# A change to a kernel

A Trainium2 kernel in raw Bass. Each change is traced through the code before it is run; then its result is given, and at the end why.

## The inputs

The reference program's inputs, by name, type and shape:

~~~text
x: float32 [1250, 512]
src: int32 [40000]
dst: int32 [40000]
edge_attr_20: float32 [40000, 20]
edge_attr_3: float32 [40000, 3]
edge_weight: float32 [40000]
L0_gnn_W1: float32 [512, 512]
L0_gnn_b1: float32 [512]
L0_gnn_W2: float32 [512, 512]
L0_gnn_b2: float32 [512]
L1_gnn_W_self1: float32 [512, 512]
L1_gnn_W_neigh1: float32 [512, 512]
L1_gnn_b1: float32 [512]
L1_gnn_W_self2: float32 [512, 512]
L1_gnn_W_neigh2: float32 [512, 512]
L1_gnn_b2: float32 [512]
L2_gnn_W: float32 [512, 512]
L2_gnn_bias: float32 [512]
L3_gnn_W_in2f_s: float32 [128, 128]
L3_gnn_W_in2f_v: float32 [128, 128]
L3_gnn_Wf1: float32 [20, 128]
L3_gnn_bf1: float32 [128]
L3_gnn_Wf2: float32 [128, 768]
L3_gnn_bf2: float32 [768]
L3_gnn_W1_s: float32 [256, 128]
L3_gnn_W1_v: float32 [256, 128]
L3_gnn_W2_s: float32 [128, 128]
L3_gnn_W2_v: float32 [128, 128]
~~~

## The kernel

This version passes the check below. Parts that the changes do not touch are left out, as marked.

~~~python
import math
from contextlib import ExitStack
import numpy as np
import concourse.bass as bass
from concourse import mybir
P = 128
N, D, E = 1250, 512, 40000
NT = (N + P - 1) // P
TAIL = N - (NT - 1) * P
KT = D // P
PIECES = [(0, 512), (512, 512), (1024, N - 1024)]
EP, EJ = 125, 320
PARTS = 2
PJ = EJ // PARTS
LJ = 32
SRC = PARTS
BUCKETS = [NT * NT] * PARTS + [NT]
COL0 = [h * PJ for h in range(PARTS)] + [0]
COLS = [PJ] * PARTS + [EJ]
QUANT_LOG2 = [7] * PARTS + [9]
LOTS_PER_BANK = [4] * PARTS + [16]
AB = 4
PART_CHUNKS = 2 * AB * math.ceil((E // PARTS + NT * NT * (P - 1)) // P / (2 * AB))
PAIR_CHUNKS = PARTS * PART_CHUNKS
GROUP = 4
GROUPS = (E + NT * (GROUP * P - 1)) // (GROUP * P)
GROUPS += GROUPS % 2
SRC_CHUNKS = GROUPS * GROUP
CHUNKS = [PART_CHUNKS] * PARTS + [SRC_CHUNKS]
SLOTS = [PART_CHUNKS] * PARTS + [GROUPS]
PAIR_COLS, SRC_COLS = 4, 32
STAGED = 4
BURST = 8
FILL = 44
assert SRC_CHUNKS % FILL == 0
C_ONE, C_Y, C_R, C_SRC, C_DST = 20, 21, 24, 25, 26
ATT = 21
SIDE = C_DST - ATT
PRODUCTS = 6
AW_COLS = (NT - 1) * N + NT * P
MSG = 8 * P
Y0 = float(1.0 / np.sqrt(4.0 * np.pi))
Y1_SCALE = float(np.sqrt(3.0 / (4.0 * np.pi)))
EPS = 1e-5
STAGES = [("l0_xT", NT), ("l0_up", NT), ("l0_agg", 12), ("l0_down", NT),
          ("l1_xT", NT), ("deg", 3), ("l1a_agg", 12), ("l1a_out", NT),
          ("l1b_xT", NT), ("l1b_agg", 12), ("l1b_out", NT),
          ("l2_xT", NT), ("l2_h", NT), ("l2_agg", NT), ("l3_xT", NT), ("l3_z", NT)]
NB = 8
def build(nc, x, src, dst, edge_attr_20, edge_attr_3, edge_weight,
          l0_w1, l0_b1, l0_w2, l0_b2, l1_ws1, l1_wn1, l1_b1, l1_ws2, l1_wn2, l1_b2,
          l2_w, l2_b, w_in_s, w_in_v, wf1, bf1, wf2, bf2, w1_s, w1_v, w2_s, w2_v, out):
    f32, bf16, i32, u32 = mybir.dt.float32, mybir.dt.bfloat16, mybir.dt.int32, mybir.dt.uint32
    ALU, ACT, AX = mybir.AluOpType, mybir.ActivationFunctionType, mybir.AxisListType
    ds = bass.ds
    pair_tables = [nc.dram_tensor(f"pair_table{h}", [P * PART_CHUNKS, PAIR_COLS], f32, kind="Internal").ap() for h in range(PARTS)]
    src_table = nc.dram_tensor("src_table", [P * SRC_CHUNKS, SRC_COLS], f32, kind="Internal").ap()
    records = nc.dram_tensor("records", [EP, EJ * SRC_COLS], f32, kind="Internal").ap()
    z_table = nc.dram_tensor("z_table", [N, D], f32, kind="Internal").ap()
    ctx = ExitStack()
    with ctx:
        def sb(name, shape, dt=f32):
            return ctx.enter_context(nc.sbuf_tensor(name, shape, dt))
        def sem(name):
            return ctx.enter_context(nc.semaphore(name))
        adj_t = sb("adj_t", [P, 2 * AW_COLS])
        adj = adj_t[:, :].rearrange("p (k n) -> p k n", k=2)
        dense = sb("dense", [P, NT * D + 2 * KT * N])
        xb = dense[:, 0:NT * D].rearrange("p (t n) -> p t n", t=NT)
        T1 = dense[:, NT * D:NT * D + KT * N].rearrange("p (k n) -> p k n", k=KT)
        T2 = dense[:, NT * D + KT * N:NT * D + 2 * KT * N].rearrange("p (k n) -> p k n", k=KT)
        xa_t = sb("xa", [P, NT * D])
        xa = xa_t[:, :].rearrange("p (t n) -> p t n", t=NT)
        wring = sb("wring", [P, 2, KT, D])
        shared = sb("shared", [P, N + D])
        PAIR_AT = 7168
        pair_sb = dense[:, PAIR_AT:PAIR_AT + PAIR_CHUNKS * PAIR_COLS].rearrange("p (h c) -> p h c", h=PARTS)
        rdeg = shared[:, 0:N]
        bias_sb = shared[:, N:N + D]
        iota = sb("iota", [P, P])
        ident = sb("ident", [P, P])
        onesb = sb("onesb", [P, P], bf16)
        trib = sb("trib", [P, P], bf16)
        tri2 = sb("tri2", [LJ, 2 * LJ], bf16)
        ident2 = sb("ident2", [2 * LJ, LJ], bf16)
        iotab = sb("iotab", [P, P], bf16)
        window = sb("window", [P, 2 * LJ], bf16)
        ones_f = sb("ones_f", [P, P])
        pcol = sb("pcol", [P, 1])
        ybuf = sb("ybuf", [P, D])
        pair_rows = dense[:, 14592:14592 + EJ].bitcast(i32)
        src_rows = sb("src_rows", [P, EJ], i32)[:, :]
        pair_offs = ybuf[0:1, 0:PAIR_CHUNKS].bitcast(i32)
        src_offs = sb("src_offs", [1, P], i32)[:, :]
        rows_i = [pair_rows[:, h * PJ:(h + 1) * PJ] for h in range(PARTS)] + [src_rows]
        offs = [pair_offs[:, h * PART_CHUNKS:(h + 1) * PART_CHUNKS] for h in range(PARTS)] + [src_offs]
        b1col = sb("b1col", [P, KT])
        lnt = sb("lnt", [P, 12])
        at = [0]
        def carve(parts, n, dt=f32):
            words = n if dt != bf16 else (n + 1) // 2
            v = adj_t[0:parts, at[0]:at[0] + words]
            at[0] += words
            return v if dt == f32 else v.bitcast(dt)
        ind = [carve(EP, COLS[k] * BUCKETS[k], bf16).rearrange("p (j b) -> p j b", b=BUCKETS[k]) for k in range(PARTS + 1)]
        src_i, dst_i, tmp_i, tmp2_i = [carve(EP, EJ, i32) for _ in range(4)]
        src_tile, dst_tile, tmp_f, weight_f = [carve(EP, EJ) for _ in range(4)]
        pair_key = carve(EP, EJ)
        keys = [pair_key[:, h * PJ:(h + 1) * PJ] for h in range(PARTS)] + [src_tile]
        pos_f = carve(EP, EJ)
        sq = ind[1][:, :, :].rearrange("p a b -> p (a b)")[:, 0:2 * 3 * EJ].bitcast(f32).rearrange("p (j i) -> p j i", i=3)
        xyz = carve(EP, 3 * EJ).rearrange("p (j i) -> p j i", i=3)
        prod_w = max(LOTS_PER_BANK[k] * BUCKETS[k] for k in range(PARTS + 1))
        prod = [dense[0:EP, 13952:13952 + prod_w], carve(EP, prod_w)]
        cnt_col = prod[1][0:LJ, 0:COLS[SRC] // LJ * NT]
        cnt_w = [COLS[k] // LJ * BUCKETS[k] for k in range(PARTS + 1)]
        zeros_w = carve(P, max(cnt_w), bf16)
        cnt_sb = [carve(LJ, w, bf16) for w in cnt_w]
        rest_i = carve(P, max(cnt_w), i32)
        base_i = carve(P, max(cnt_w), i32)
        base_parts = carve(P, max(cnt_w), bf16)
        nch_i, end_c, start_c, step_w, cmp_w, nch_f = [carve(P, BUCKETS[0], i32 if k == 0 else f32) for k in range(6)]
        offcol = carve(P, 4)
        chunk_no = carve(P, 4)
        fill = dense[:, 12928:12928 + PART_CHUNKS * PAIR_COLS]
        assert at[0] <= 2 * AW_COLS
        rec0 = dense[0:EP, 0:EJ * SRC_COLS].rearrange("p (j w) -> p j w", w=SRC_COLS)
        pair_rec = dense[0:EP, EJ * SRC_COLS:EJ * (SRC_COLS + PAIR_COLS)].rearrange("p (j w) -> p j w", w=PAIR_COLS)
        attr_half = wring[0:EP, :, :, :].rearrange("p a b c -> p (a b c)")[:, 0:EJ // 2 * 20].rearrange("p (j w) -> p j w", w=20)
        fill32 = dense[:, EJ * (SRC_COLS + PAIR_COLS):EJ * (SRC_COLS + PAIR_COLS) + FILL * SRC_COLS].rearrange("p (c w) -> p c w", w=SRC_COLS)
        st_idx = sb("st_idx", [P, 2, STAGED], i32)
        st_rec = sb("st_rec", [P, 2, 4 * SRC_COLS])
        sel_b = dense[:, 0:2 * AB * P].bitcast(bf16).rearrange("p (c k n) -> p c k n", k=2, n=P)
        sel_f = dense[:, 2 * AB * P:6 * AB * P].rearrange("p (c k n) -> p c k n", k=2, n=P)
        assert KT * N <= PJ * BUCKETS[0] // 2
        xT0 = adj_t[:, 0:KT * N].rearrange("p (k n) -> p k n", k=KT)
        at[0] = 0
        agg = carve(P, NT * MSG)
        zg = carve(P, 2 * GROUP * D).rearrange("p (s c n) -> p s c n", s=2, c=GROUP)
        recg = carve(P, 2 * GROUP * SRC_COLS).rearrange("p (s c w) -> p s c w", s=2, c=GROUP)
        side = carve(P, 2 * GROUP * SIDE).rearrange("p (s c w) -> p s c w", s=2, c=GROUP)
        dsti = carve(P, 2 * GROUP, i32).rearrange("p (s c) -> p s c", s=2)
        msg = carve(P, GROUP * (MSG + P)).rearrange("p (c n) -> p c n", c=GROUP)
        hT = carve(P, 2 * D).rearrange("p (s n) -> p s n", s=2)
        att = carve(P, 2 * GROUP * PRODUCTS * ATT, bf16).rearrange("p (s c k w) -> p s c k w", s=2, c=GROUP, k=PRODUCTS)
        att_rest = carve(P, GROUP * ATT).rearrange("p (c w) -> p c w", c=GROUP)
        fT = carve(PRODUCTS * ATT, 2 * D, bf16).rearrange("p (s n) -> p s n", s=2)
        identb = carve(P, P, bf16)
        sp = carve(P, D)
        vy = carve(P, GROUP * P).rearrange("p (c n) -> p c n", c=GROUP)
        oh = carve(P, GROUP * P).rearrange("p (c n) -> p c n", c=GROUP)
        aT = carve(P, 2 * MSG).rearrange("p (s m n) -> p s m n", s=2, m=8)
        svT = T1[:, 1, 0:2 * D].rearrange("p (s n) -> p s n", s=2)
        assert at[0] <= 2 * AW_COLS
        wl = wring[:, :, :, :].rearrange("p a b c -> p (a b c)")
        wl_at = [0]
        def wcarve(parts, n, dt=f32):
            words = n if dt != bf16 else n // 2
            v = wl[0:parts, wl_at[0]:wl_at[0] + words]
            wl_at[0] += words
            return v if dt == f32 else v.bitcast(dt)
        in_w = wcarve(P, 2 * P).rearrange("p (k n) -> p k n", k=2)
        w1s = wcarve(P, 2 * P).rearrange("p (k n) -> p k n", k=2)
# ... lines 164 to 177 left out
        ps = [ctx.enter_context(nc.psum_tensor(f"ps{i}", [P, 512], f32)) for i in range(6)]
        ps67 = ctx.enter_context(nc.psum_tensor("ps67", [P, 1024], f32))
        bank = [ps[i][:, :] for i in range(6)] + [ps67[:, 0:512], ps67[:, 512:1024]]
# ... lines 181 to 205 left out
        pair_in = [sem(f"pair_in{h}") for h in range(PARTS)]
# ... lines 207 to 213 left out
        sel_ready = sem("sel_ready")
        selw_ready = sem("selw_ready")
        blk_done, blk_added = sem("blk_done"), sem("blk_added")
# ... lines 217 to 237 left out
        def wait_alone(eng, s, value):
            eng.wait_ge(s, value).then_inc(tick, 1)
        class Chain:
            def __init__(self, eng, s):
                self.eng, self.s, self.n = eng, s, 0
            def __call__(self, ins):
                self.n += 1
                ins.then_inc(self.s, 1)
                self.eng.wait_ge(self.s, self.n)
# ... lines 247 to 252 left out
        def rows_of(t):
            return P if t < NT - 1 else TAIL
        PAIR_SCATTERED = 16 * PJ // 2
        SRC_SCATTERED = 16 * EJ // 2
        AB_IT = PAIR_CHUNKS // (2 * AB)
        PART_IT = AB_IT // PARTS
# ... lines 259 to 262 left out
        def _(sp_eng):
# ... lines 264 to 279 left out
            sp_eng.dma_start(xa[0:TAIL, NT - 1, :], x[(NT - 1) * P:N, :]).then_inc(x_in, 16)
            sp_eng.dma_start(b1col[:, :], l0_b1.rearrange("(m p) -> p m", p=P), allow_slow_non_contiguous=True).then_inc(b1_in, 16)
            ring = [(l0_w1, None), (l0_w2, None), (l1_ws1, "l0_agg"), (l1_wn1, "l0_down"),
                    (l1_ws2, "l1a_out"), (l1_wn2, "l1a_out"), (l2_w, "l1b_out")]
            sp_eng.wait_ge(attr_used, 2)
            biases = {1: (l0_b2, None), 3: (l1_b1, "l0_down"), 5: (l1_b2, "l1a_out"), 6: (l2_b, "l1b_out")}
            for q, (w, after) in enumerate(ring):
# ... lines 287 to 289 left out
                if q == 1:
# ... lines 291 to 293 left out
                    for h in range(PARTS):
                        for k in range(2):
                            sp_eng.wait_ge(pair_scat[h][k], PAIR_SCATTERED)
                        sp_eng.dma_start(pair_sb[:, h, :], pair_tables[h].rearrange("(p c) w -> p (c w)", p=P)).then_inc(pair_in[h], 16)
                    sp_eng.wait_ge(blk_added, PAIR_CHUNKS)
                    sp_eng.dma_start(xb[:, 0:NT - 1, :], x[0:(NT - 1) * P, :].rearrange("(t p) n -> p t n", p=P)).then_inc(x_again, 16)
                    sp_eng.dma_start(xb[0:TAIL, NT - 1, :], x[(NT - 1) * P:N, :]).then_inc(x_again, 16)
# ... lines 301 to 316 left out
            def load_group(i, s):
                g = 2 * i + s
                if not isinstance(i, int) or i > 0:
                    wait_alone(sp_eng, att_step, 4 * (g - 1))
                    wait_alone(sp_eng, side_ready, g - 1)
                    wait_alone(sp_eng, dsti_ready, g - 1)
                sp_eng.dma_start(recg[:, s, :, :].rearrange("p c w -> p (c w)"),
                                 tsrc[:, ds(g * (GROUP * SRC_COLS), GROUP * SRC_COLS)]).then_inc(rec_in[s], 16)
            for k in range(2):
                sp_eng.wait_ge(src_scat[k], SRC_SCATTERED)
# ... lines 327 to 333 left out
        def _(pool):
# ... lines 335 to 345 left out
            for h in range(2):
                link(g.tensor_scalar(tri2[:, h * LJ:(h + 1) * LJ], iota[0:LJ, 0:LJ], pcol[0:LJ, :], None, ALU.is_gt))
                link(g.tensor_copy(ident2[h * LJ:(h + 1) * LJ, :], ident[h * LJ:(h + 1) * LJ, h * LJ:(h + 1) * LJ]))
            g.tensor_copy(iotab[:, :], iota[:, :]).then_inc(consts, 1)
            link(g.memset(fill, 0.0))
            fv = fill.rearrange("p (c w) -> p c w", w=PAIR_COLS)
# ... lines 352 to 369 left out
            def stage(i, k):
                j = i * (2 * STAGED) + k * STAGED
                pool.dma_start(st_rec[0:EP, k, :], records[:, ds(j * SRC_COLS, STAGED * SRC_COLS)]).then_inc(st_load[k], 16)
                g.tensor_copy(st_idx[0:EP, k, :], rows_i[SRC][0:EP, ds(j, STAGED)]).then_inc(staged, 1)
            def scatter(i, k):
                wait_alone(pool, staged, 2 * i + k + 1)
                wait_alone(pool, st_load[k], 16 * (i + 1))
                for c in range(STAGED):
                    g.indirect_dma_start(out=src_table, out_offset=bass.IndirectOffsetOnAxis(ap=st_idx[0:EP, k, c:c + 1].bitcast(u32), axis=0),
                                         in_=st_rec[0:EP, k, c * SRC_COLS:(c + 1) * SRC_COLS], in_offset=None).then_inc(src_scat[k], 16)
            def turn(i):
                for k in range(2):
                    if not isinstance(i, int) or i > 0:
                        wait_alone(pool, src_scat[k], 16 * STAGED * i)
                    stage(i, k)
                    scatter(i, k)
# ... lines 386 to 390 left out
            def split(i, s):
                gi = 2 * i + s
                if not (isinstance(gi, int) and gi < 2):
                    wait_alone(pool, fT_done, gi - 1)
                x, parts = recg[:, s, :, 0:ATT], att[:, s, :, :, :]
                g.tensor_copy(parts[:, :, 0:3, :], x.unsqueeze(2).to_broadcast([P, GROUP, 3, ATT])).then_inc(att_step, 1)
                wait_alone(pool, att_step, 4 * gi + 1)
                g.tensor_tensor(att_rest, x, parts[:, :, 0, :], ALU.subtract).then_inc(att_step, 1)
                wait_alone(pool, att_step, 4 * gi + 2)
                g.tensor_copy(parts[:, :, 3:5, :], att_rest.unsqueeze(2).to_broadcast([P, GROUP, 2, ATT])).then_inc(att_step, 1)
                wait_alone(pool, att_step, 4 * gi + 3)
                g.tensor_tensor(parts[:, :, 5, :], att_rest, parts[:, :, 3, :], ALU.subtract).then_inc(att_step, 1)
            def gather(i, s, c):
                gi = 2 * i + s
# ... lines 405 to 418 left out
                g.indirect_dma_start(out=zg[:, s, c, :], out_offset=None, in_=z_table,
                                     in_offset=bass.IndirectOffsetOnAxis(ap=dsti[:, s, c:c + 1].bitcast(u32), axis=0)).then_inc(z_in[s][c], 16)
            def group(i, s, tail=False):
                nxt = (i, 1) if s == 0 else (i + 1, 0)
                for c in range(GROUP):
                    if c < 2:
                        gather(i, s, c + 2)
                    elif not tail:
                        gather(*nxt, c - 2)
# ... lines 428 to 439 left out
        def _(pe):
            mm = nc.tensor.matmul
            def bank_for(name, k):
                n = first[name] + k
                if n >= NB:
                    before, kb = place[n - NB]
                    pe.wait_ge(done[before], kb + 1)
                return bank[n % NB]
            def agg_T(name, feats, ready, k_of):
                for m in range(KT):
                    for q, (c0, w) in enumerate(PIECES):
# ... lines 451 to 456 left out
                        if name == "l0_agg":
                            tiles = [t for t in range(NT) if c0 <= t * P < c0 + w]
                            for t in tiles:
                                r = rows_of(t)
                                last = mm(b[:, t * P - c0:t * P - c0 + r], feats[:, t, m * P:(m + 1) * P], ident[:, 0:r],
                                          start=False, stop=t == tiles[-1])
                        last.then_inc(full, 1)
            def transposed(name, feats, ready):
                for t in range(NT):
                    b, r = bank_for(name, t), rows_of(t)
                    if ready is not None:
                        pe.wait_ge(ready, t + 1)
                    for m in range(KT):
                        last = nc.tensor.transpose(b[:, m * P:m * P + r], feats[0:r, t, m * P:(m + 1) * P], ident[0:r, 0:r])
                    last.then_inc(full, 1)
            def rows_product(name, parts):
                for t in range(NT):
                    b, r = bank_for(name, t), rows_of(t)
                    for a, (lhs, w) in enumerate(parts):
                        for k in range(KT):
                            last = mm(b[0:r, :], lhs[:, k, t * P:t * P + r], w[:, k, :], start=a == 0 and k == 0,
                                      stop=a == len(parts) - 1 and k == KT - 1)
                    last.then_inc(full, 1)
            def sort(s):
                B, L, LT = BUCKETS[s], LOTS_PER_BANK[s], COLS[s] // LJ
                W = LT * B
                if s != SRC:
                    if s:
                        pe.wait_ge(offs_out, s)
                    mm(bank[0][0:LJ, 0:W], zeros_w[0:EP, 0:LJ], zeros_w[0:EP, 0:W], start=True, stop=False)
                    for t in range(LT):
                        pe.wait_ge(ind_ready[s], t + 1)
                        for j in range(LJ):
                            mm(bank[0][0:LJ, t * B:(t + 1) * B], window[0:EP, LJ - 1 - j:2 * LJ - 1 - j],
                               ind[s][:, t * LJ + j, :], start=False, stop=False)
                    mm(bank[0][0:LJ, 0:W], zeros_w[0:EP, 0:LJ], zeros_w[0:EP, 0:W], start=False, stop=True).then_inc(cnt_done[s], 1)
                pe.wait_ge(cnt_sb_ready[s], 1)
                for t in range(LT):
                    for t2 in range(t + 1):
                        lhs = tri2[:, :] if t2 == t else onesb[0:LJ, 0:2 * LJ]
                        mm(bank[1][0:2 * LJ, t * B:(t + 1) * B], lhs, cnt_sb[s][:, t2 * B:(t2 + 1) * B],
                           start=t2 == 0, stop=t2 == t)
                for t in range(LT):
                    last = mm(bank[2][:, 0:B], onesb[0:LJ, :], cnt_sb[s][:, t * B:(t + 1) * B], start=t == 0, stop=t == LT - 1)
                last.then_inc(base_done[s], 1)
                pe.wait_ge(base_ready[s], 2)
                if s == SRC:
                    pe.wait_ge(ind_ready[s], 1)
                for n in range(COLS[s] // L):
                    b = 4 + n % 2
                    if n >= 2:
                        pe.wait_ge(pos_read[s], n - 1)
                    t, j = n * L // LJ, n * L % LJ
                    mm(bank[b][0:EP, 0:L * B], trib[0:EP, 0:EP],
                       ind[s][:, n * L:(n + 1) * L, :].rearrange("p a b -> p (a b)"), start=True, stop=False)
                    for c in range(L):
                        col = ident2[:, j + c:j + c + 1].to_broadcast([2 * LJ, EP])
                        last = mm(bank[b][0:EP, c * B:(c + 1) * B], col, base_parts[0:2 * LJ, t * B:(t + 1) * B], start=False, stop=c == L - 1)
                    last.then_inc(pos_done[s], 1)
                tiles = math.ceil(SLOTS[s] / P)
                pe.wait_ge(offs_ready[s], tiles)
                for t in range(tiles):
                    last = mm(bank[3][0:1, t * P:(t + 1) * P], offcol[:, t:t + 1], ident[:, :], start=True, stop=True)
                last.then_inc(off_done[s], 1)
            pe.wait_ge(consts, 1)
            for s in range(PARTS):
                sort(s)
            def blocks(i, h):
                for c in range(h * AB, (h + 1) * AB):
                    n = i * (2 * AB) + c
                    if c == h * AB and not (isinstance(i, int) and i == 0):
                        pe.wait_ge(blk_added, n - AB)
                    pe.wait_ge(selw_ready, n + 1)
                    mm(bank[c][:, 0:P], sel_b[:, c, 0, :], sel_b[:, c, 1, :], start=True, stop=True)
                    mm(bank[c][:, P:2 * P], sel_f[:, c, 0, :], sel_f[:, c, 1, :], start=True, stop=True).then_inc(blk_done, 1)
            def x_times_w1():
                pe.wait_ge(x_in, 33)
                transposed("l0_xT", xa, None)
                pe.wait_ge(w_in[0], 16)
                pe.wait_ge(done["l0_xT"], NT)
                rows_product("l0_up", [(xT0, wring[:, 0, :, :])])
            w0, w1 = wring[:, 0, :, :], wring[:, 1, :, :]
            pe.wait_ge(offs_out, PARTS)
            x_times_w1()
            pe.wait_ge(done["l0_up"], NT)
            sort(SRC)
            pe.wait_ge(offs_out, PARTS + 1)
            pe.wait_ge(adj_zero, 1)
            blocks(0, 0)
            blocks(0, 1)
            with pe.Fori(1, AB_IT) as i:
                blocks(i, 0)
                blocks(i, 1)
            pe.wait_ge(blk_added, PAIR_CHUNKS)
            agg_T("l0_agg", xa, None, 0)
            pe.wait_ge(w_in[1], 16)
            pe.wait_ge(done["l0_agg"], 12)
            rows_product("l0_down", [(T2, w1)])
            transposed("l1_xT", xa, done["l0_down"])
            for q, (c0, w) in enumerate(PIECES):
                b = bank_for("deg", q)
                pe.wait_ge(ones_ready, 1)
                for t in range(NT):
                    last = mm(b[:, 0:w], ones_f[:, :], adj[:, 0, t * N + c0:t * N + c0 + w], start=t == 0, stop=t == NT - 1)
                last.then_inc(full, 1)
            agg_T("l1a_agg", xa, None, 0)
# ... lines 563 to 579 left out
            for t in range(NT):
                b, r = bank_for("l2_agg", t), rows_of(t)
                for k in range(NT):
                    last = mm(b[0:r, :], adj[0:rows_of(k), 1, k * N + t * P:k * N + t * P + r], xb[0:rows_of(k), k, :],
                              start=k == 0, stop=k == NT - 1)
                last.then_inc(full, 1)
            for t in range(NT):
                b, r = bank_for("l3_xT", t), rows_of(t)
                pe.wait_ge(done["l2_agg"], t + 1)
                for m in range(KT):
                    part = xa[0:r, t, 0:P] if m == 0 else xa[0:r, t, P + m - 1:D:3]
                    last = nc.tensor.transpose(b[:, m * P:m * P + r], part, ident[0:r, 0:r])
                last.then_inc(full, 1)
            pe.wait_ge(in_w_ready, 1)
            for t in range(NT):
                b, r = bank_for("l3_z", t), rows_of(t)
                pe.wait_ge(done["l3_xT"], t + 1)
                for m in range(KT):
                    last = mm(b[0:r, m * P:(m + 1) * P], T2[:, m, t * P:t * P + r], in_w[:, 0 if m == 0 else 1, :], start=True, stop=True)
                last.then_inc(full, 1)
            bU, bW = bank[1], bank[2:2 + GROUP]
            def attrs_T(i, s):
                gi = 2 * i + s
                pe.wait_ge(att_step, 4 * gi + 4)
                if not (isinstance(i, int) and gi == 0):
                    pe.wait_ge(fT_ready, gi)
                for c in range(GROUP):
                    last = nc.tensor.transpose(fT_bank[:, c * P:(c + 1) * P], att[:, s, c, :, :].rearrange("p k w -> p (k w)"), identb)
                last.then_inc(fT_done, 1)
            def filter_in(i, s):
                gi = 2 * i + s
                pe.wait_ge(fT_ready, gi + 1)
                if not (isinstance(i, int) and gi == 0):
                    pe.wait_ge(h_ready, gi)
                mm(bU, wf1_sb, fT[:, s, :], start=True, stop=True).then_inc(u_done, 1)
            def filter_out(i, s, c):
                n = GROUP * (2 * i + s) + c
                if c == 0:
                    pe.wait_ge(h_ready, 2 * i + s + 1)
                if not (isinstance(n, int) and n < GROUP):
                    pe.wait_ge(msg_ready, n - GROUP + 1)
                mm(bW[c], hT[:, s, c * P:(c + 1) * P], wf2_sb, start=True, stop=False)
                mm(bW[c], onesb[0:3, :], bf2_b, start=False, stop=True).then_inc(filt_done, 1)
            def scatter(i, s, c):
                gi = 2 * i + s
                n = GROUP * gi + c
                pe.wait_ge(msg_ready, n + 1)
                pe.wait_ge(cmul_ready, n + 1)
                pe.wait_ge(oh_ready, n + 1)
                if c == 0 and not (isinstance(i, int) and gi == 0):
                    pe.wait_ge(agg_added, gi)
                for h in range(2):
                    last = mm(bank[6 + h], oh[:, c, :], msg[:, c, h * D:(h + 1) * D], start=c == 0, stop=c == GROUP - 1)
                last.then_inc(scat_chunk, 1)
            def group(i, s, tail=False):
                nxt = (i, 1) if s == 0 else (i + 1, 0)
                filter_out(i, s, 2)
# ... lines 637 to 660 left out
            group(L3_IT - 1, 0)
            group(L3_IT - 1, 1, tail=True)
            pe.wait_ge(agg_added, GROUPS)
            tbank = [(bank[0], bank[1]), (bank[4], bank[5])]
            svbank, obank = (bank[2], bank[6]), (bank[3], bank[7])
            def sums_T(t):
                s = t % 2
                if t >= 2:
                    pe.wait_ge(aT_ready, 2 * (t - 1))
                for m in range(8):
                    col = t * MSG + m * P
                    last = nc.tensor.transpose(tbank[s][m // 4][:, (m % 4) * P:(m % 4) * P + P], agg[:, col:col + P], ident[:, :])
                last.then_inc(t_done, 1)
            def mixed(t):
                s = t % 2
                pe.wait_ge(aT_ready, 2 * (t + 1))
                if t >= 2:
                    pe.wait_ge(svT_ready, t - 1)
                for k in range(2):
                    mm(svbank[s][:, 0:P], w1s[:, k, :], aT[:, s, k, :], start=k == 0, stop=k == 1)
                for k in range(2):
                    last = mm(svbank[s][:, P:D], w1v[:, k, :], aT[:, s, 2 + 3 * k:5 + 3 * k, :].rearrange("p m n -> p (m n)"),
                              start=k == 0, stop=k == 1)
                last.then_inc(sv_done, 1)
            def outputs(t):
                s = t % 2
                pe.wait_ge(svT_ready, t + 1)
                if t >= 2:
                    pe.wait_ge(o_read, t - 1)
                for m in range(KT):
                    last = mm(obank[s][:, m * P:(m + 1) * P], svT[:, s, m * P:(m + 1) * P], w2sv[:, 0 if m == 0 else 1, :], start=True, stop=True)
                last.then_inc(o_done, 1)
            sums_T(0)
# ... lines 694 to 701 left out
        def _(act):
            A = nc.scalar.activation
            link = Chain(act, achain)
            act.dma_start(weight_f, edge_weight.rearrange("(p j) -> p j", p=EP)).then_inc(weight_in, 16)
            for h in range(2):
                act.wait_ge(attr_in, 16 * (h + 1))
                A(rec0[:, h * (EJ // 2):(h + 1) * (EJ // 2), 0:20], attr_half, ACT.Copy).then_inc(attr_used, 1)
            act.wait_ge(attr_used, 2)
            act.wait_ge(weight_in, 16)
            A(rec0[:, :, C_R:C_R + 1], weight_f.unsqueeze(2), ACT.Copy).then_inc(recs_ready, 1)
            act.wait_ge(sq_ready, 1)
            A(tmp_f, tmp_f, ACT.Sqrt).then_inc(norm_ready, 1)
            def taken(name, k):
                act.wait_ge(full, first[name] + k + 1)
                return bank[(first[name] + k) % NB]
            def copies_T(name, to=T2):
                for t in range(NT):
                    r = rows_of(t)
                    A(to[:, :, t * P:t * P + r], taken(name, t).rearrange("p (k n) -> p k n", k=KT)[:, :, 0:r], ACT.Copy).then_inc(done[name], 1)
            act.wait_ge(offs_out, 1)
            copies_T("l0_xT", xT0)
            for t in range(NT):
                A(xa[0:rows_of(t), t, :], taken("l0_up", t)[0:rows_of(t), :], ACT.Copy).then_inc(done["l0_up"], 1)
            def sel_w(i, h):
                for c in range(h * AB, (h + 1) * AB):
                    n = i * (2 * AB) + c
                    act.wait_ge(sel_ready, n + 1)
                    A(sel_f[:, c, 0, :], sel_b[:, c, 0, :], ACT.Copy)
                    A(sel_f[:, c, 1, :], sel_b[:, c, 1, :], ACT.Copy, scale=dense[:, ds(n * PAIR_COLS + (PAIR_AT + 2), 1)]).then_inc(selw_ready, 1)
            for h in range(2):
                sel_w(0, h)
            with act.Fori(1, AB_IT) as i:
                for h in range(2):
                    sel_w(i, h)
            act.wait_ge(b1_in, 16)
            for m in range(KT):
                for q, (c0, w) in enumerate(PIECES):
                    A(T2[:, m, c0:c0 + w], taken("l0_agg", m * 3 + q)[:, 0:w], ACT.Relu, bias=b1col[:, m:m + 1]).then_inc(done["l0_agg"], 1)
            def roots(a):
                for t in range(NT):
                    r = rows_of(t)
                    act.wait_ge(var_ready, a * NT + t + 1)
                    A(lnt[0:r, 8:9], lnt[0:r, 8:9], ACT.Sqrt).then_inc(std_ready, 1)
            roots(0)
            copies_T("l1_xT")
            copies_T("l1b_xT")
            roots(1)
            copies_T("l2_xT")
            for t in range(NT):
                r = rows_of(t)
                A(xb[0:r, t, :], taken("l2_h", t)[0:r, :], ACT.Copy).then_inc(done["l2_h"], 1)
            roots(2)
            copies_T("l3_xT")
            for t in range(NT):
                r = rows_of(t)
                A(xb[0:r, t, :], taken("l3_z", t)[0:r, :], ACT.Copy).then_inc(done["l3_z"], 1)
                act.wait_ge(done["l3_z"], t + 1)
                act.dma_start(z_table[t * P:t * P + r, :], xb[0:r, t, :]).then_inc(z_out, 16)
            def attrs(i, s):
                gi = 2 * i + s
                act.wait_ge(fT_done, gi + 1)
                if not (isinstance(gi, int) and gi < 2):
                    act.wait_ge(u_done, gi - 1)
                A(fT[:, s, :], fT_bank, ACT.Copy).then_inc(fT_ready, 1)
            def softplus_exp(i, s):
                gi = 2 * i + s
                act.wait_ge(u_done, gi + 1)
                if not (isinstance(gi, int) and gi == 0):
                    act.wait_ge(h_ready, gi)
                A(sp, bank[1], ACT.Abs).then_inc(sp_chain, 1)
                act.wait_ge(sp_chain, 2 * gi + 1)
                A(sp, sp, ACT.Exp, scale=-1.0).then_inc(sp_chain, 1)
            def softplus_log(i, s):
                gi = 2 * i + s
                act.wait_ge(sp_chain, 2 * gi + 2)
                A(sp, sp, ACT.Ln, scale=0.5, bias=half_t).then_inc(sp_ready, 1)
            def c_part(i, s, c):
                n = GROUP * (2 * i + s) + c
                act.wait_ge(msg_a, n + 1)
                if not (isinstance(n, int) and n < GROUP):
                    act.wait_ge(scat_chunk, n - GROUP + 1)
                for k in range(3):
                    last = A(msg[:, c, (2 + k) * P:(3 + k) * P], msg[:, c, MSG:MSG + P], ACT.Copy,
                             scale=side[:, s, c, C_Y - ATT + k:C_Y - ATT + k + 1])
                last.then_inc(cmul_ready, 1)
            def group(i, s, tail=False):
                nxt = (i, 1) if s == 0 else (i + 1, 0)
                c_part(i, s, 0)
                if not tail:
                    attrs(*nxt)
                c_part(i, s, 1)
                if not tail:
                    softplus_exp(*nxt)
                c_part(i, s, 2)
                if not tail:
                    softplus_log(*nxt)
                c_part(i, s, 3)
# ... lines 799 to 810 left out
            def sums(t):
                s = t % 2
                act.wait_ge(t_done, t + 1)
                if t >= 2:
                    act.wait_ge(sv_done, t - 1)
                for h in range(2):
                    A(aT[:, s, 4 * h:4 * h + 4, :].rearrange("p m n -> p (m n)"), bank[4 * s + h], ACT.Copy).then_inc(aT_ready, 1)
            sums(0)
            for t in range(NT):
# ... lines 820 to 826 left out
                sv = bank[2 + 4 * s]
                A(svT[:, s, P:D], sv[:, P:D], ACT.Copy).then_inc(act_sv, 1)
                spt = sp[:, s * P:(s + 1) * P]
                link(A(spt, sv[:, 0:P], ACT.Abs))
                link(A(spt, spt, ACT.Exp, scale=-1.0))
                A(spt, spt, ACT.Ln, scale=0.5, bias=half_t).then_inc(act_sv, 1)
            act.wait_ge(var_ready, 3 * NT + 1)
            A(stat[:, 1, :], stat[:, 1, :], ACT.Sqrt).then_inc(std_ready, 1)
# ... lines 835 to 839 left out
        def _(dve):
# ... lines 841 to 856 left out
            def sort(s):
                B, L, q, LT = BUCKETS[s], LOTS_PER_BANK[s], QUANT_LOG2[s], COLS[s] // LJ
                W = LT * B
                for t in range(LT if s != SRC else 1):
                    j = slice(t * LJ, (t + 1) * LJ) if s != SRC else slice(0, EJ)
                    w = j.stop - j.start
                    v.tensor_tensor(ind[s][:, j, :], keys[s][:, j].unsqueeze(2).to_broadcast([EP, w, B]),
                                    iota[0:EP, 0:B].unsqueeze(1).to_broadcast([EP, w, B]), ALU.is_equal).then_inc(ind_ready[s], 1)
                if s == 0:
                    dve.wait_ge(weight_in, 16)
# ... lines 867 to 884 left out
                link(v.tensor_tensor_scan(end_c[:, 0:B], ones_f[:, 0:B], nch_f[:, 0:B], 0.0, ALU.mult, ALU.add))
                link(v.tensor_tensor(start_c[:, 0:B], end_c[:, 0:B], nch_f[:, 0:B], ALU.subtract))
                link(v.tensor_scalar(start_c[:, 0:B], start_c[:, 0:B], float(1 << q), None, ALU.mult))
                R = 2 * LJ
# ... lines 889 to 891 left out
                v.tensor_copy(base_parts[LJ:R, 0:W], rest_i[LJ:R, 0:W]).then_inc(base_ready[s], 1)
                v.tensor_tensor(base_parts[0:LJ, 0:W], base_i[0:LJ, 0:W], rest_i[0:LJ, 0:W], ALU.subtract).then_inc(base_ready[s], 1)
                def chunk_steps():
                    for t in range(math.ceil(SLOTS[s] / P)):
                        link(v.tensor_scalar(cmp_w[:, 0:B], end_c[:, 0:B], chunk_no[:, t:t + 1], None, ALU.is_le))
                        link(v.tensor_tensor(cmp_w[:, 0:B], cmp_w[:, 0:B], step_w[:, 0:B], ALU.mult))
                        v.tensor_reduce(offcol[:, t:t + 1], cmp_w[:, 0:B], AX.X, ALU.add).then_inc(offs_ready[s], 1)
                        dve.wait_ge(offs_ready[s], t + 1)
# ... lines 900 to 910 left out
                        dve.wait_ge(pos_step[s], n + 1)
                        o = slice((n + 1) * L - LJ, (n + 1) * L)
                        j = slice(c0 + o.start, c0 + o.stop)
                        link(v.tensor_copy(tmp_i[:, j], pos_f[:, j]))
                        link(v.tensor_scalar(tmp2_i[:, j], tmp_i[:, j], P - 1, None, ALU.bitwise_and))
                        link(v.tensor_scalar(tmp_i[:, j], tmp_i[:, j], 7, None, ALU.arith_shift_right))
                        v.scalar_tensor_tensor(rows_i[s][0:EP, o], tmp2_i[:, j], float(CHUNKS[s]), tmp_i[:, j], ALU.mult, ALU.add).then_inc(rows_ready[s], 1)
                        if o.start == 0:
                            chunk_steps()
                dve.wait_ge(off_done[s], 1)
                v.tensor_copy(offs[s], bank[3][0:1, 0:math.ceil(SLOTS[s] / P) * P]).then_inc(offs_out, 1)
                dve.wait_ge(offs_out, s + 1)
            v.memset(ones_f[:, :], 1.0).then_inc(ones_ready, 1)
            dve.wait_ge(ones_ready, 1)
            for s in range(PARTS):
                sort(s)
            dve.wait_ge(xyz_in, 16)
            link(v.tensor_tensor(sq, xyz, xyz, ALU.mult))
            v.tensor_reduce(tmp_f, sq, AX.X, ALU.add).then_inc(sq_ready, 1)
            dve.wait_ge(norm_ready, 1)
            link(v.reciprocal(tmp_f, tmp_f))
            link(v.tensor_scalar(tmp_f, tmp_f, Y1_SCALE, None, ALU.mult))
            v.tensor_tensor(rec0[:, :, C_Y:C_Y + 3], xyz, tmp_f.unsqueeze(2).to_broadcast([EP, EJ, 3]), ALU.mult).then_inc(recs_ready, 1)
            sort(SRC)
            dve.wait_ge(full, first["l0_up"] + NT)
            v.memset(adj_t[:, :], 0.0).then_inc(adj_zero, 1)
            dve.wait_ge(adj_zero, 1)
            dve.wait_ge(pair_in[0], 16)
            def select(i, c):
                n = i * (2 * AB) + c
                col = n * PAIR_COLS + PAIR_AT
                v.tensor_scalar(sel_b[:, c, 0, :], iotab[:, :], dense[:, ds(col, 1)], None, ALU.is_equal)
                v.tensor_scalar(sel_b[:, c, 1, :], iotab[:, :], dense[:, ds(col + 1, 1)], None, ALU.is_equal).then_inc(sel_ready, 1)
            def half(i, h, first=False, last=False):
                n = i * (2 * AB) + h * AB
                if not last:
                    if not first:
                        dve.wait_ge(blk_done, n - AB)
                    select(i, h * AB)
                if not first:
                    before = n - 2 * AB
                    _, places = nc.values_load_multi_w_load_instructions(
                        pair_offs[0:1, ds(before, AB)], engines=[mybir.EngineType.DVE], min_val=0, max_val=AW_COLS - P,
                        skip_runtime_bounds_check_because="a sum of some of the steps between blocks; all of them make the last block's place")
                for k in range(AB):
                    if not first:
                        if last and k == 0:
                            dve.wait_ge(blk_done, before + AB)
                        if not (isinstance(n, int) and before + k == 0):
                            dve.wait_ge(blk_added, before + k)
                        a = adj[:, :, ds(places[k], P)]
                        v.tensor_tensor(a, a, bank[h * AB + k][:, 0:2 * P].rearrange("p (k n) -> p k n", k=2), ALU.add).then_inc(blk_added, 1)
                    if not last and k < AB - 1:
                        select(i, h * AB + k + 1)
            for h in range(2):
                half(0, h, first=True)
            for h in range(2):
                half(1, h)
            for p in range(PARTS):
                if p:
                    dve.wait_ge(pair_in[p], 16)
                with dve.Fori(2 if p == 0 else p * PART_IT, (p + 1) * PART_IT) as i:
                    for h in range(2):
                        half(i, h)
            for h in range(2):
                half(AB_IT, h, last=True)
            def taken(name, k):
                dve.wait_ge(full, first[name] + k + 1)
                return bank[(first[name] + k) % NB]
            norms = [0]
            def normalise(y, o, r):
                norms[0] += 1
                link(v.bn_stats(lnt[0:r, 0:6], y))
                link(v.bn_aggr(lnt[0:r, 6:8], lnt[0:r, 0:6]))
                v.tensor_scalar(lnt[0:r, 8:9], lnt[0:r, 7:8], EPS, None, ALU.add).then_inc(var_ready, 1)
                dve.wait_ge(std_ready, norms[0])
                link(v.reciprocal(lnt[0:r, 8:9], lnt[0:r, 8:9]))
                return v.tensor_scalar(o, y, lnt[0:r, 6:7], lnt[0:r, 8:9], ALU.subtract, ALU.mult)
            def residual(name, loaded, relu, old=xa):
                dve.wait_ge(bias_in, loaded)
                for t in range(NT):
                    r = rows_of(t)
                    y = ybuf[0:r, :]
                    if t:
                        dve.wait_ge(done[name], t)
                    link(v.tensor_tensor(y, taken(name, t)[0:r, :], bias_sb[0:r, :], ALU.add))
                    if relu:
                        link(v.scalar_tensor_tensor(y, y, 0.0, old[0:r, t, :], ALU.max, ALU.add))
# ... lines 999 to 1001 left out
            def scaled_T(name):
                for m in range(KT):
                    for q, (c0, w) in enumerate(PIECES):
                        v.tensor_tensor(T1[:, m, c0:c0 + w], taken(name, m * 3 + q)[:, 0:w], rdeg[:, c0:c0 + w], ALU.mult).then_inc(done[name], 1)
            dve.wait_ge(x_again, 32)
            residual("l0_down", 16, relu=False, old=xb)
            for q, (c0, w) in enumerate(PIECES):
                link(v.tensor_scalar(rdeg[:, c0:c0 + w], taken("deg", q)[:, 0:w], 1.0, None, ALU.max))
# ... lines 1010 to 1019 left out
            scaled_T("l1b_agg")
            residual("l1b_out", 48, relu=True)
            residual("l2_agg", 64, relu=True)
            dve.wait_ge(full, first["l2_h"] + NT)
            v.memset(half_t, 0.5).then_inc(l3w_ready, 1)
# ... lines 1025 to 1032 left out
            def deinterleave(o, i):
                o = o.rearrange("p (k h f) -> p h f k", k=2, h=2)
                i = i.rearrange("p (h f k) -> p h f k", h=2, k=2)
                for h in range(2):
                    link(v.tensor_copy(o[:, h], i[:, h]))
# ... lines 1038 to 1057 left out
            def hidden(i, s):
                gi = 2 * i + s
                dve.wait_ge(sp_ready, gi + 1)
                if not (isinstance(gi, int) and gi < 2):
                    dve.wait_ge(filt_done, GROUP * (gi - 1))
                v.scalar_tensor_tensor(hT[:, s, :], bank[1], 0.0, sp, ALU.max, ALU.add).then_inc(h_ready, 1)
            def one_hot(i, s, c):
                n = GROUP * (2 * i + s) + c
                if c == 0:
                    dve.wait_ge(side_ready, 2 * i + s + 1)
                if not (isinstance(n, int) and n < GROUP):
                    dve.wait_ge(scat_chunk, n - GROUP + 1)
                v.tensor_scalar(oh[:, c, :], iota[:, :], side[:, s, c, C_SRC - ATT:C_SRC - ATT + 1], side[:, s, c, C_R - ATT:C_R - ATT + 1],
                                ALU.is_equal, ALU.mult).then_inc(oh_ready, 1)
            def messages(i, s, c, nxt=None):
                n = GROUP * (2 * i + s) + c
# ... lines 1074 to 1095 left out
            def add_sums(i, s):
                gi = 2 * i + s
                off = dve.value_load(src_offs[0:1, ds(gi, 1)], min_val=0, max_val=(NT - 1) * MSG)
                dve.wait_ge(scat_chunk, GROUP * (gi + 1))
                if isinstance(gi, int) and gi == 0:
                    dve.wait_ge(agg_zero, 1)
                else:
                    dve.wait_ge(agg_added, gi)
                a = agg[:, ds(off, MSG)]
                v.tensor_tensor(a, a, ps67[:, :], ALU.add).then_inc(agg_added, 1)
            def group(i, s, head=False, tail=False):
                one_hot(i, s, 0)
                messages(i, s, 0)
                if not head:
                    add_sums(i if s == 1 else i - 1, 1 - s)
                for c in range(1, GROUP):
                    one_hot(i, s, c)
                    messages(i, s, c, nxt=(i if s == 0 else i + 1, 1 - s) if c == GROUP - 1 and not tail else None)
# ... lines 1114 to 1122 left out
            def activated(t):
                s = t % 2
                dve.wait_ge(act_sv, 2 * t + 2)
                v.scalar_tensor_tensor(svT[:, s, 0:P], bank[2 + 4 * s][:, 0:P], 0.0, sp[:, s * P:(s + 1) * P], ALU.max, ALU.add).then_inc(svT_ready, 1)
            def finish(t):
                s, r = t % 2, rows_of(t)
                dve.wait_ge(o_done, t + 1)
                y, o = xa[0:r, t, :], bank[3 + 4 * s]
                link(v.tensor_tensor(y[:, 0:P], o[0:r, 0:P], y[:, 0:P], ALU.add))
                yv = y[:, P:D].rearrange("p (d i) -> p i d", i=3)
                v.tensor_tensor(yv, o[0:r, P:D].rearrange("p (i d) -> p i d", i=3), yv, ALU.add).then_inc(o_read, 1)
                dve.wait_ge(o_read, t + 1)
                link(v.bn_stats(lnt[0:r, 0:6], y))
                link(v.bn_aggr(stat[0:r, :, t], lnt[0:r, 0:6]))
# ... lines 1137 to 1144 left out
            for t in range(NT):
                y = xa[0:rows_of(t), t, :]
                r = rows_of(t)
                v.tensor_scalar(y, y, stat[0:r, 0, t:t + 1], stat[0:r, 1, t:t + 1], ALU.subtract, ALU.mult).then_inc(y_ready, 1)
def kernel(x, src, dst, edge_attr_20, edge_attr_3, edge_weight, L0_gnn_W1, L0_gnn_b1, L0_gnn_W2, L0_gnn_b2,
           L1_gnn_W_self1, L1_gnn_W_neigh1, L1_gnn_b1, L1_gnn_W_self2, L1_gnn_W_neigh2, L1_gnn_b2,
# ... lines 1151 to 1163 left out
    for name, a in given.items():
        a = np.ascontiguousarray(a)
        arrays["in_" + name] = a
        aps[name] = nc.dram_tensor("in_" + name, a.shape, mybir.dt.from_np(a.dtype), kind="ExternalInput").ap()
    aps["out"] = nc.dram_tensor("out_x", (N, D), mybir.dt.float32, kind="ExternalOutput").ap()
# ... lines 1169 to 1172 left out
~~~

## The check

Each version is built for the chip and then run in the instruction-level simulator with its race detector on. The run must end, and the outputs must be finite and agree with the reference within bounds. A version can fail by a data race, a semaphore race, a deadlock, NaN or inf, wrong values, a read of memory that it has not written, or a refusal by the build. The simulator fills memory that was never written with NaN and refuses most reads of bytes that still belong to an earlier tile. The race detector takes semaphore waits and drains, with what follows from them, as order. Queue order serves between TensorE's matmuls and transposes, except in the row-tile case below; on another engine it does not order a compute instruction's write after an earlier compute instruction's read, whatever the distance. It also counts as data races, when nothing orders them, two engines on one PSUM bank and 32-partition quadrant, reads included; two matmuls from different row tiles of one tiling mode into one bank and quadrant; and two Pool instructions in which different Q7 cores both read or both write the same 16 partitions, the cores being counted from each operand's start partition. A wait on an engine's compute instruction covers its earlier compute instructions. Most reads of SBUF or PSUM bytes last written under another tensor's name are refused, padding included.

## Change 1, to the kernel above

~~~diff
--- before.py
+++ after.py
@@ -50,7 +50,7 @@
 def build(nc, x, src, dst, edge_attr_20, edge_attr_3, edge_weight,
           l0_w1, l0_b1, l0_w2, l0_b2, l1_ws1, l1_wn1, l1_b1, l1_ws2, l1_wn2, l1_b2,
           l2_w, l2_b, w_in_s, w_in_v, wf1, bf1, wf2, bf2, w1_s, w1_v, w2_s, w2_v, out):
-    f32, bf16, i32, u32 = mybir.dt.float32, mybir.dt.bfloat16, mybir.dt.int32, mybir.dt.uint32
+    f32, f32r, bf16, i32, u32 = mybir.dt.float32, mybir.dt.float32r, mybir.dt.bfloat16, mybir.dt.int32, mybir.dt.uint32
     ALU, ACT, AX = mybir.AluOpType, mybir.ActivationFunctionType, mybir.AxisListType
     ds = bass.ds
     pair_tables = [nc.dram_tensor(f"pair_table{h}", [P * PART_CHUNKS, PAIR_COLS], f32, kind="Internal").ap() for h in range(PARTS)]
@@ -65,7 +65,9 @@
             return ctx.enter_context(nc.semaphore(name))
         adj_t = sb("adj_t", [P, 2 * AW_COLS])
         adj = adj_t[:, :].rearrange("p (k n) -> p k n", k=2)
-        dense = sb("dense", [P, NT * D + 2 * KT * N])
+        with nc.sbuf_tensor("dense", [P, NT * D + 2 * KT * N], f32) as dense:
+            pass
+        dense_r = sb("dense_r", [P, NT * D + 2 * KT * N], f32r)
         xb = dense[:, 0:NT * D].rearrange("p (t n) -> p t n", t=NT)
         T1 = dense[:, NT * D:NT * D + KT * N].rearrange("p (k n) -> p k n", k=KT)
         T2 = dense[:, NT * D + KT * N:NT * D + 2 * KT * N].rearrange("p (k n) -> p k n", k=KT)
@@ -130,8 +132,10 @@
         fill32 = dense[:, EJ * (SRC_COLS + PAIR_COLS):EJ * (SRC_COLS + PAIR_COLS) + FILL * SRC_COLS].rearrange("p (c w) -> p c w", w=SRC_COLS)
         st_idx = sb("st_idx", [P, 2, STAGED], i32)
         st_rec = sb("st_rec", [P, 2, 4 * SRC_COLS])
-        sel_b = dense[:, 0:2 * AB * P].bitcast(bf16).rearrange("p (c k n) -> p c k n", k=2, n=P)
-        sel_f = dense[:, 2 * AB * P:6 * AB * P].rearrange("p (c k n) -> p c k n", k=2, n=P)
+        sel = dense_r[:, 0:8 * AB * P].rearrange("p (c k n) -> p c k n", k=4, n=P)
+        HI_AT = PAIR_AT + PAIR_CHUNKS * PAIR_COLS
+        w_hi = dense_r[:, HI_AT:HI_AT + PAIR_CHUNKS].rearrange("p (h c) -> p h c", h=PARTS)
+        assert HI_AT + PAIR_CHUNKS <= 10 * 1024
         assert KT * N <= PJ * BUCKETS[0] // 2
         xT0 = adj_t[:, 0:KT * N].rearrange("p (k n) -> p k n", k=KT)
         at[0] = 0
@@ -527,8 +531,8 @@
                     if c == h * AB and not (isinstance(i, int) and i == 0):
                         pe.wait_ge(blk_added, n - AB)
                     pe.wait_ge(selw_ready, n + 1)
-                    mm(bank[c][:, 0:P], sel_b[:, c, 0, :], sel_b[:, c, 1, :], start=True, stop=True)
-                    mm(bank[c][:, P:2 * P], sel_f[:, c, 0, :], sel_f[:, c, 1, :], start=True, stop=True).then_inc(blk_done, 1)
+                    mm(bank[c][:, 0:2 * P], sel[:, c, 0, :], sel[:, c, 1:3, :].rearrange("p k n -> p (k n)"), start=True, stop=False)
+                    mm(bank[c][:, P:2 * P], sel[:, c, 0, :], sel[:, c, 3, :], start=False, stop=True).then_inc(blk_done, 1)
             def x_times_w1():
                 pe.wait_ge(x_in, 33)
                 transposed("l0_xT", xa, None)
@@ -726,8 +730,8 @@
                 for c in range(h * AB, (h + 1) * AB):
                     n = i * (2 * AB) + c
                     act.wait_ge(sel_ready, n + 1)
-                    A(sel_f[:, c, 0, :], sel_b[:, c, 0, :], ACT.Copy)
-                    A(sel_f[:, c, 1, :], sel_b[:, c, 1, :], ACT.Copy, scale=dense[:, ds(n * PAIR_COLS + (PAIR_AT + 2), 1)]).then_inc(selw_ready, 1)
+                    A(sel[:, c, 2, :], sel[:, c, 1, :], ACT.Copy, scale=dense_r[:, ds(n + HI_AT, 1)].bitcast(f32))
+                    A(sel[:, c, 3, :], sel[:, c, 1, :], ACT.Copy, scale=dense[:, ds(n * PAIR_COLS + (PAIR_AT + 3), 1)]).then_inc(selw_ready, 1)
             for h in range(2):
                 sel_w(0, h)
             with act.Fori(1, AB_IT) as i:
@@ -935,12 +939,17 @@
             dve.wait_ge(full, first["l0_up"] + NT)
             v.memset(adj_t[:, :], 0.0).then_inc(adj_zero, 1)
             dve.wait_ge(adj_zero, 1)
-            dve.wait_ge(pair_in[0], 16)
+            def split_weights(h):
+                dve.wait_ge(pair_in[h], 16)
+                rec = pair_sb[:, h, :].rearrange("p (c w) -> p c w", w=PAIR_COLS)
+                link(v.tensor_copy(w_hi[:, h, :], rec[:, :, 2]))
+                link(v.tensor_tensor(rec[:, :, 3], rec[:, :, 2], w_hi[:, h, :], ALU.subtract))
+            split_weights(0)
             def select(i, c):
                 n = i * (2 * AB) + c
                 col = n * PAIR_COLS + PAIR_AT
-                v.tensor_scalar(sel_b[:, c, 0, :], iotab[:, :], dense[:, ds(col, 1)], None, ALU.is_equal)
-                v.tensor_scalar(sel_b[:, c, 1, :], iotab[:, :], dense[:, ds(col + 1, 1)], None, ALU.is_equal).then_inc(sel_ready, 1)
+                v.tensor_scalar(sel[:, c, 0, :], iotab[:, :], dense[:, ds(col, 1)], None, ALU.is_equal)
+                v.tensor_scalar(sel[:, c, 1, :], iotab[:, :], dense[:, ds(col + 1, 1)], None, ALU.is_equal).then_inc(sel_ready, 1)
             def half(i, h, first=False, last=False):
                 n = i * (2 * AB) + h * AB
                 if not last:
@@ -968,7 +977,7 @@
                 half(1, h)
             for p in range(PARTS):
                 if p:
-                    dve.wait_ge(pair_in[p], 16)
+                    split_weights(p)
                 with dve.Fori(2 if p == 0 else p * PART_IT, (p + 1) * PART_IT) as i:
                     for h in range(2):
                         half(i, h)
~~~

### Trace

1. Hunks in order.
 - The dtype line adds `f32r`.
 - `dense` is now allocated in a `with` that ends at once; `dense_r`, same shape, f32r, follows it.
 - `sel_b`/`sel_f` become `sel`, words 0 to 8*AB*P of `dense_r`; `w_hi` is new, at `HI_AT`.
 - `blocks`: both matmuls now write overlapping columns of `bank[c]`.
 - `sel_w`: two ACT copies with new sources and scales.
 - `split_weights` is added on DVE in place of the two `pair_in` waits; `select` writes `sel`.

2. Sizes. NT = 10, so (20000 + 100*127)//128 = 255, and PART_CHUNKS = 8*ceil(255/8) = 256. PAIR_CHUNKS = 512, AB_IT = 64, PART_IT = 32. `sel` is words 0..4096 (512 per slot, eight slots). `pair_sb` is 7168..9216. `HI_AT` = 9216 and `w_hi` is 9216..9728, so the assert against 10240 holds. `sel`, `pair_sb` and `w_hi` are pairwise disjoint.

3. Does `dense_r` fit? `adj_t` is 100240 bytes, `dense` 60480, `xa` 20480, `wring` 16384 and `shared` 7048: already 204632. A second 60480 cannot exist, so the change needs `dense_r` to take the bytes that the closed `with` gave back. It is requested directly afterwards with the same byte size and nothing between, and the Bass allocation is released on leaving the context. If so, the total is unchanged. That exact placement is the builder's, and it carries a small residual risk.

4. Two names over one range: does any read cross names?
 - `sel` 0 and 1 are written by DVE through `dense_r`, 2 and 3 by ACT through `dense_r`. PE and ACT read them through `dense_r`.
 - `w_hi` is written through `dense_r`, read by DVE in the subtraction, and by ACT as `dense_r[:, ds(n + HI_AT, 1)].bitcast(f32)`, a view of the same tensor.
 - Columns 0, 1 and 2 of `pair_sb` come from the DMA under `dense`; column 3 is rewritten by DVE under `dense`, and ACT reads it from `dense`.
 None of these crosses.

5. Later readers under `dense`. After the blocks, words 0..4096 hold `dense_r` bytes. `xb[:, 0:NT - 1, :]` is reloaded over words 0..4608 on all 128 partitions, which covers `sel`. The short last tile, 98 rows, lies at 4608..5120, where `sel` never reached, so its unwritten rows hold no foreign bytes from this change. `w_hi` lies in T1 (5120..10120), inside k = 3 (8870..10120). `scaled_T` writes `T1[:, m, c0:c0 + w]` for every m and piece, so all of T1 is rewritten under `dense`. T2 starts at 10120, above `w_hi`. Whether left-out lines read T1 earlier cannot be seen.

6. Who held the new words before? `rec0` spans 0..10240 on 125 partitions, so words 3072..4096 and 9216..9728 are record columns that the store into `records` reads. The `pair_sb` load overwrites 7168..9216 of that range, and `select` wrote words 0..1024 of it after the same `pair_in[0]` wait. SP lines 291-293, before that load, are left out; whether they wait for the entire store is not printed. The assert bound 10*1024 is exactly the end of `rec0`. The `pair_in[1]` load writes 8192..9216 and may run while DVE writes `w_hi[:, 0, :]` at 9216..9472; the two are disjoint.

7. `split_weights` ordering. `dve.wait_ge(pair_in[h], 16)` meets one DMA's full count, on a semaphore for that half alone. `link(v.tensor_copy(...))` waits for completion before the subtraction reads `w_hi`; the Trainium skill says the Vector engine's DRAIN does not make a same-engine read-after-write safe, and the link is such a semaphore wait. The second link finishes column 3 before any `select`. ACT's read of `w_hi` and column 3 follows `act.wait_ge(sel_ready, n + 1)`, raised by a later DVE instruction. That closes both new reads for half 0.

8. Half 1: are its weights split before they are needed? With p = 0 the loop runs i = 2..31, and selections reach n = 255. Then `split_weights(1)` runs outside the Fori, so the static link count stays right. The loop i = 32..63 selects n = 256..511, and column 512 of `w_hi` is never indexed: the last read is word 9216 + 511. `half(AB_IT, h, last=True)` selects nothing. ACT at n = 256 waits for sel_ready 257, which comes after the split. No cycle arises, since `pair_in[1]` depends on scatters, not on the blocks.

9. Slot reuse in `sel`. i = 0 fills slots 0..7 without waits. At i = 1, h = 0, n = 8: `dve.wait_ge(blk_done, n - AB)` is 4, so chunks 0..3 have finished on PE; DVE then rewrites slots 0..3. ACT's reads of those slots precede `selw_ready`, which PE awaited before the matmuls, so `blk_done` covers them too. ACT rewrites parts 2 and 3 after sel_ready 9, itself after that wait. In the middle, i = 32, h = 1: n = 260, wait 256, covering old chunks 252..255 in slots 4..7. Last, i = 63, h = 1: n = 508, wait 504, covering 500..503. Only ACT's second copy increments, but a wait on it covers the first.

10. PSUM. The first matmul has start=True over columns 0..256: bits cleared for the bank, then count in 0..128 and the high product in 128..256. The second, start=False, finds the bits set in 128..256 and adds the low product. Could the missing stop on 0..128 matter? The Trainium skill says `last_mm` has no observable effect, and `sort` in the passing code likewise stops only on its last columns and reads all of them. Both matmuls are TensorE, in program order; `blk_done` rides on the second, and bank reuse still waits for `blk_added` n - AB. For n = 8 that is 4, so the reader of bank 0..3 is done.

11. Operand rules. Both matmul operands are f32r, and their producers write f32r outputs: DVE comparisons and ACT copies. The moving view `sel[:, c, 1:3, :]` is 256 contiguous words, within 512. Scalar pointers are f32, `[P, 1]`; the bitcast keeps the element size, so the dynamic offset stands. Both inputs of the subtraction start at partition 0. No GpSimd access is added.

12. Values. The selectors are 0 or 1, exact. The high part is the weight rounded on the f32r write, the low part is the f32 remainder, itself rounded once. One-hot times high, plus one-hot times low, restores nearly full fp32 precision. If the write did not round, the remainder would be zero and only f32r precision would remain; the Trainium skill does not say how many bits that is. Operand roles hold: part 0 is stationary as `sel_b[:, c, 0]` was, part 1 moving, so counts stay in columns 0..128 and weights in 128..256. Padding rows have finite zero fill, hence a finite remainder.

13. Weighing. No fault followed from the printed lines. Riskiest is the second name over the same bytes: the handover to `xb` is closed by `sp_eng.wait_ge(blk_added, PAIR_CHUNKS)` and the full reload, and the new ACT scale reads by `act.wait_ge(sel_ready, n + 1)`. Remaining doubt rests on allocator reuse and the left-out wait before the `pair_sb` load. The forecast is that it passes.

Verdict before the run: it passes the check (chance of passing: 82 in 100).

### Result

The version passed the check. It also gave the right result on a Trainium2 chip.

## Why change 1 passed

A near version read memory that it had not written, or went out of bounds:

~~~text
RuntimeError: Attempt to read data for sbuf tensor dense (id: 7) accessed memory that's potentially conflicting with
  - dense_r (line 63, 
~~~

From that version to this one:

~~~diff
--- before.py
+++ after.py
@@ -731,5 +731,5 @@
                     n = i * (2 * AB) + c
                     act.wait_ge(sel_ready, n + 1)
-                    A(sel[:, c, 2, :], sel[:, c, 1, :], ACT.Copy, scale=dense[:, ds(n + HI_AT, 1)])
+                    A(sel[:, c, 2, :], sel[:, c, 1, :], ACT.Copy, scale=dense_r[:, ds(n + HI_AT, 1)].bitcast(f32))
                     A(sel[:, c, 3, :], sel[:, c, 1, :], ACT.Copy, scale=dense[:, ds(n * PAIR_COLS + (PAIR_AT + 3), 1)]).then_inc(selw_ready, 1)
             for h in range(2):
~~~

`dense` and `dense_r` are two tensors over the same bytes: the `with nc.sbuf_tensor("dense", ...)` block closes at once and `dense_r` takes the freed space. The deciding rule is the check's: most reads of SBUF or PSUM bytes last written under another tensor's name are refused. The message shows it applied.

The easiest break is the weight scale. `v.tensor_copy(w_hi[:, h, :], rec[:, :, 2])` writes the high parts through `dense_r`, since `w_hi` is a view of it. Most scales and keys beside it are read through `dense`. The near version read the high part that way too, with `scale=dense[:, ds(n + HI_AT, 1)]`, and was refused: a read for tensor `dense` met bytes conflicting with `dense_r`. The message does not print the instruction, but the two versions differ in that operand alone. `dense_r[:, ds(n + HI_AT, 1)].bitcast(f32)` reads the same word under its writer's name.

The other reads match as well. Column 3 is written through `pair_sb`, a view of `dense`, and read through `dense`; `sel` is written and read through `dense_r`. Later, `xb` is reloaded over `sel`, and `scaled_T` rewrites all of `T1`, where `w_hi` lies. Order for the scales comes from the two `link` calls and `act.wait_ge(sel_ready, n + 1)`.

The trace in hindsight. The forecast was right. Step 4 decided it: it paired each write and read by tensor name and singled out `dense_r[:, ds(n + HI_AT, 1)].bitcast(f32)`, the operand that the near version got wrong. Step 5 completed it for later readers of the bytes. Recounted: 204632 bytes, `sel` at 0..4096, `w_hi` at 9216..9728, waits of 4, 256 and 504.

Step 3 guessed the placement of `dense_r`, and the pass with the near message, which reports the two tensors in conflict, settles that they overlap. Steps 5 and 6 left doubts on unprinted lines, an earlier read of T1 and the wait before the `pair_sb` load; the passing run showed no fault from either. The chip's correct result also answers step 12's doubt about precision for this input.

To carry over. When a change lays two named tensors over the same bytes, list each word's last writer by tensor name and check that every read, scale pointers with computed offsets included, goes through that name, with a bitcast where the dtype differs.
